# A change to a kernel

A Trainium2 kernel in Tile. Each change is traced through the code before it is run; then its result is given, and at the end why.

## The inputs

From the reference program:

~~~python
kernel_name = 'mk_conv_preact_d2_conv_nhwc512_b660c7'
def setup_inputs(seed: int = 0):
    np.random.seed(seed)
    _w = jnp.asarray
    def _rec_inputs():
        import jax
        import jax.numpy as jnp
        _gk = jax.random.key(seed)
        x = -0.0002928 + 1 * jax.random.normal(jax.random.fold_in(_gk, 1), (8, 32, 32, 512), jnp.float32)
        return x
    x = _rec_inputs()
    def _L0_conv_setup():
        import jax, jax.numpy as jnp
        import numpy as np
        DIM = 512
        HEAD_DIM = 32
        NUM_HEADS = DIM // HEAD_DIM
        SCALE = HEAD_DIM ** (-0.5)
        key = jax.random.key(seed)
        k1, k2, k3 = jax.random.split(key, 3)
        B, H, W, C = (8, 32, 32, DIM)
        x = jax.random.normal(k1, (B, H, W, C), dtype=jnp.float32)
        w_qkv = jax.random.normal(k2, (C, 3 * C), dtype=jnp.float32) * C ** (-0.5)
        w_proj = jax.random.normal(k3, (C, C), dtype=jnp.float32) * C ** (-0.5)
        b_proj = jnp.zeros((C,), dtype=jnp.float32)
        return {'x': x, 'w_qkv': w_qkv, 'w_proj': w_proj, 'b_proj': b_proj}
    _L0_conv_all = _L0_conv_setup()
    _L0_conv_in = {k: v for k, v in _L0_conv_all.items() if k in ('w_qkv', 'w_proj', 'b_proj', )}
    del _L0_conv_all
    def _L1_conv_setup():
        import jax, jax.numpy as jnp
        import numpy as np
        NUM_HEADS = 4
        KEY_DIM = 128
        def rel_to_abs(rel):
            B, heads, L, ww, dim = rel.shape
            flat = rel.reshape(B, heads, L, ww * (2 * ww - 1))[:, :, :, ww - 1:-1]
            return flat.reshape(B, heads, L, ww, 2 * (ww - 1))[..., :ww]
        def relative_logits(pos_q, pos_emb_w, pos_emb_h):
            q_w = jnp.transpose(pos_q, (0, 3, 1, 2, 4))
            rel_w = jnp.einsum('bhxyd,dr->bhxyr', q_w, pos_emb_w)
            rel_w = rel_to_abs(rel_w)
            q_h = jnp.transpose(pos_q, (0, 3, 2, 1, 4))
            rel_h = jnp.einsum('bhyxd,dr->bhyxr', q_h, pos_emb_h)
            rel_h = rel_to_abs(rel_h)
            rel_h = jnp.transpose(rel_h, (0, 1, 3, 2, 4))
            return rel_w[:, :, :, :, None, :] + rel_h[:, :, :, :, :, None]
        key = jax.random.key(seed)
        ks = jax.random.split(key, 7)
        B, H, W, C = (8, 32, 32, 512)
        emb = NUM_HEADS * KEY_DIM
        stddev = KEY_DIM ** (-0.5)
        return {'x': jax.random.normal(ks[0], (B, H, W, C), jnp.float32), 'Wq': jax.random.normal(ks[1], (C, emb), jnp.float32) * 0.02, 'Wk': jax.random.normal(ks[2], (C, emb), jnp.float32) * 0.02, 'Wv': jax.random.normal(ks[3], (C, emb), jnp.float32) * 0.02, 'Wo': jax.random.normal(ks[4], (emb, emb), jnp.float32) * 0.02, 'pos_emb_w': jax.random.normal(ks[5], (KEY_DIM, 2 * W - 1), jnp.float32) * stddev, 'pos_emb_h': jax.random.normal(ks[6], (KEY_DIM, 2 * H - 1), jnp.float32) * stddev}
    _L1_conv_all = _L1_conv_setup()
    _L1_conv_in = {k: v for k, v in _L1_conv_all.items() if k in ('Wq', 'Wk', 'Wv', 'Wo', 'pos_emb_w', 'pos_emb_h', )}
    del _L1_conv_all
    return {
        "x": x,
        "L0_conv_w_qkv": _L0_conv_in["w_qkv"],
        "L0_conv_w_proj": _L0_conv_in["w_proj"],
        "L0_conv_b_proj": _L0_conv_in["b_proj"],
        "L1_conv_Wq": _L1_conv_in["Wq"],
        "L1_conv_Wk": _L1_conv_in["Wk"],
        "L1_conv_Wv": _L1_conv_in["Wv"],
        "L1_conv_Wo": _L1_conv_in["Wo"],
        "L1_conv_pos_emb_w": _L1_conv_in["pos_emb_w"],
        "L1_conv_pos_emb_h": _L1_conv_in["pos_emb_h"],
    }
~~~

## The kernel

This version passes the check below. Parts that the changes do not touch are left out, as marked.

~~~python
import math
from contextlib import ExitStack, nullcontext
import concourse.bass as bass
import concourse.tile as tile
from concourse import mybir
from concourse.masks import make_identity
from concourse._compat import with_exitstack
F32 = mybir.dt.float32
BF16 = mybir.dt.bfloat16
I32 = mybir.dt.int32
AF = mybir.ActivationFunctionType
ALU = mybir.AluOpType
AX = mybir.AxisListType
PSUM = bass.MemoryType.PSUM
P = 128
# ... lines 16 to 18 left out
BLOCKS = 8
# ... lines 20 to 35 left out
):
    nc = tc.nc
    B, IH, IW, C = x.shape
    N = IH * IW
    CC = C // P
    NT = N // P
    NB = 512
    NH = N // NB
    D0 = 32
    H1, D1 = 4, 128
    HB = P // D0
    xf = x.rearrange("b h w c -> b (h w) c")
    of = out.rearrange("b h w c -> b (h w) c")
    consts = ctx.enter_context(tc.tile_pool(name="consts", bufs=1))
    mem = ctx.enter_context(tc.tile_pool(name="mem", bufs=1))
    small = ctx.enter_context(tc.tile_pool(name="small", bufs=1))
    psum = ctx.enter_context(tc.tile_pool(name="psum", bufs=1, space=PSUM))
    dram = ctx.enter_context(
        tc.tile_pool(name="scratch", bufs=1, space=bass.MemoryType.DRAM)
# ... lines 55 to 63 left out
    def wide_tile(name, shape=None):
        return wide[0][1].tile(shape or [P, NB // P, NB], F32, tag="ps", name=name, bufs=1)
    open_wide()
    def block(name, shape=None, dtype=F32):
        return mem.tile(shape or [P, CC, N], dtype, tag="block", name=name, bufs=BLOCKS)
    def chunks(block):
        return [block[:, i, :] for i in range(CC)]
    def bank(name, shape=None):
        return psum.tile(shape or [P, NB], F32, tag="bank", name=name, bufs=3)
# ... lines 73 to 95 left out
    mvs = [consts.tile([P, 32], F32, tag=f"mv{i}", name=f"mv{i}") for i in range(2)]
    for t in mvs:
        nc.gpsimd.memset(t, 0.0)
    n_checks = B * (CC + H1) * NH
# ... lines 100 to 102 left out
    HC, HN = CC // 2, NB // 2
# ... lines 104 to 106 left out
    class Matrix:
# ... lines 108 to 114 left out
        def add_up(self, engines, store, keep=False):
# ... lines 116 to 121 left out
            ):
                engine = engines[i]
                with tc.issue_after(last_form[0].ins) if engine is nc.vector else nullcontext():
# ... lines 125 to 139 left out
    ORDER = [0, 5, 1, 4, 6, 2, 3]
    FIRST_TWO, LAST_FIVE, LAST_ALONE = [0, 1], [5, 4, 6, 2, 3], [5, 6, 4, 3, 2]
    class Stream:
        def __init__(self, plan):
# ... lines 144 to 149 left out
            for _ in ORDER:
                self.ahead()
        def load(self, n, i):
            with tc.issue_after(self.behind.ins) if self.behind is not None else nullcontext():
                self.fetch(n, i)
        def fetch(self, n, i):
# ... lines 156 to 165 left out
            elif rows:
                for c in range(HC):
                    t = mem.tile([P, HN], F32, tag="w", name=f"w_{m.name}_{n}_{i}_{c}", bufs=16)
                    nc.sync.dma_start(t, src[:, c, :])
                    got.append(t)
            else:
                t = mem.tile([P, HC, P], F32, tag="w", name=f"w_{m.name}_{n}_{i}", bufs=16)
# ... lines 173 to 178 left out
        def take(self, i):
            got = self.tiles.pop((self.at, i)) if self.plan[self.at][2] else self.tiles[self.at, i]
            return got
        def ahead(self):
# ... lines 183 to 186 left out
            if use is not None:
                self.load(*use)
        def hold(self):
            self.held = True
            return
            yield
        def release(self):
            if self.waiting:
                self.waiting -= 1
                self.held = False
                self.ahead()
                self.held = self.waiting > 0
    put = [None]
    def put_away(xT, name):
        kept = []
        for cc in range(len(xT)):
            d = dram.tile([P, N], F32, tag="kept", name=f"d_{name}_{cc}", bufs=4 * CC)
            put[0] = nc.sync.dma_start(d, xT[cc])
            kept.append(d)
        return kept
    def fetch(kept, x):
        xT = chunks(x)
        for cc in range(CC):
            nc.sync.dma_start(xT[cc], kept[cc])
        return xT
    def by_blocks(dram_rows, at):
        return dram_rows.rearrange("(t j) c -> j t c", j=32)[:, :, at : at + 32]
    def load_blocks(b, cc, h):
        xs = mem.tile([P, NB // 32, 32], F32, tag="row", name=f"xs_{b}_{cc}_{h}", bufs=3)
        for a in range(P // 32):
            nc.sync.dma_start(
                xs[32 * a : 32 * a + 32],
                by_blocks(xf[b, h * NB : (h + 1) * NB, :], cc * P + 32 * a),
            )
        return xs.rearrange("p t i -> p (t i)")
    def statistics(st, xT, cc, name):
        for h in range(NH):
            look_at(st, xT[cc][:, h * NB : (h + 1) * NB], cc, h, name)
    def look_at(st, half, cc, h, name):
        if "mv" not in st:
            st["mv"] = mvs[0]
            mvs.reverse()
        if h == 0:
            st["st"] = small.tile([P, NH, 6], F32, tag=f"st{name[0]}", name=f"st_{name}_{cc}", bufs=1)
        s = st["st"]
# ... lines 232 to 237 stand in the diff
        )
    def group_norm(st, xT, name, after=None, behind=None, out=None, apart=False):
        mv = st.pop("mv")
        def averages(out, src, tag):
            total = small.tile([P, 2], F32, tag=f"total{tag}", name=f"total{tag}_{name}")
            nc.vector.tensor_reduce(
                total, src.rearrange("p (g k) -> p g k", k=GROUP_CHANNELS), axis=AX.X, op=ALU.add
            )
            nc.vector.tensor_scalar(
                out.rearrange("p (g k) -> p g k", k=GROUP_CHANNELS),
                total.unsqueeze(2).to_broadcast([P, 2, GROUP_CHANNELS]),
                1.0 / GROUP_CHANNELS,
                None,
                op0=ALU.mult,
            )
        turned = small.tile([P, 32], F32, tag="turned", name=f"turned_{name}")
        with tc.issue_after(after().ins) if after is not None else nullcontext():
            nc.vector.transpose(turned, mv)
        avg = small.tile([P, 2, 32], F32, tag="avg", name=f"avg_{name}")
        averages(avg[:, 0, :], turned, 0)
        nc.vector.tensor_sub(turned, turned, avg[:, 0, :])
        nc.vector.tensor_mul(turned, turned, turned)
        averages(avg[:, 1, :], turned, 1)
        back = small.tile([P, 2, 32], F32, tag="back", name=f"back_{name}")
        nc.vector.transpose(back.rearrange("p a c -> p (a c)"), avg.rearrange("p a c -> p (a c)"))
        mean = back[:, 0, :CC]
        var = small.tile([P, CC], F32, tag="var", name=f"var_{name}")
        nc.vector.scalar_tensor_tensor(
            var, back[:, 0, CC : 2 * CC], GN_EPS, back[:, 1, :CC], op0=ALU.add, op1=ALU.add
        )
        if apart:
            yield 0
        rstd = small.tile([P, CC], F32, tag="rstd", name=f"rstd_{name}")
        nc.gpsimd.tensor_tensor(rstd, var, neg_half, op=ALU.pow)
        yield 0
        for cc in range(CC):
            with tc.issue_after(behind().ins) if behind is not None else nullcontext():
                nc.vector.tensor_scalar(
                    xT[cc] if out is None else out[cc],
                    xT[cc],
                    mean[:, cc : cc + 1],
                    rstd[:, cc : cc + 1],
                    op0=ALU.subtract,
                    op1=ALU.mult,
                )
            if cc % 2 or apart:
                yield 0
    in_place = [False]
    behind_sums = [False]
    begun = [None]
    half_done = [None]
    reader = [None]
    summed = [None]
    beside_norm = [False]
    added = [None]
    exps = [None]
    def by_columns(out, weights, moving, start, stop, open_sum=False):
        for g in range(P // 32):
            columns = slice(32 * g, 32 * g + 32)
            ins = nc.tensor.matmul(
                out[columns, :],
                weights[:, columns],
                moving,
                start=start,
                stop=stop,
                skip_group_check=open_sum,
            )
            if in_place[0]:
                tc.keep_in_program_order(ins)
        in_place[0] = False
    def forming(x, name, room=None, behind=None, into=None):
        a11, a12 = x[:, :HC, :NB], x[:, HC:, :NB]
        a21, a22 = x[:, :HC, NB:], x[:, HC:, NB:]
        if room is not None:
            s1, s2, s4 = [room[:, i, :].rearrange("p (c n) -> p c n", n=NB) for i in range(3)]
        else:
            s1, s2, s4 = [
                mem.tile([P, HC, NB], F32, tag=f"form{i}", name=f"f{i}_{name}", bufs=1)
                for i in (1, 2, 4)
            ]
        fs = [a11, a12, s4, a22, s1, s2, a21]
        if into is not None:
            into.extend(fs)
        for i, (op, out, one, other) in enumerate((
            (nc.vector.tensor_add, s1, a21, a22),
            (nc.vector.tensor_sub, s2, s1, a11),
            (nc.vector.tensor_sub, a21, a11, a21),
            (nc.vector.tensor_sub, s4, a12, s2),
        )):
            late = None
            if behind is not None:
                late = behind[i] if isinstance(behind, tuple) else behind
                late = late() if late is not None else None
            with tc.issue_after(late.ins) if late is not None else nullcontext():
                last_form[0] = op(out, one, other)
            yield 0
# ... lines 334 to 340 left out
    def snapshot(tag, name):
        return mem.tile([P, NB], F32, tag=tag, name=name, bufs=3 if tag == "e1" else 2)
    def taken(fs, u, rows):
        def product(out, i, start):
# ... lines 345 to 349 left out
                for t in range(2):
                    for c in range(HC):
                        by_columns(
                            out[:, t * HN : (t + 1) * HN],
                            f[:, c, (2 * u + t) * P : (2 * u + t + 1) * P],
                            w[c],
                            start and c == 0 and t == 0,
                            c == HC - 1,
                            True,
                        )
            stream.ahead()
        return product
    def seven(fs, u, rows, sink, name, hook=None):
        product = taken(fs, u, rows)
        x = bank(f"x_{name}")
        product(x, 0, True)
        p1 = snapshot("e1", f"p1_{name}")
        nc.scalar.copy(p1, x)
        yield HC
        y = bank(f"y_{name}")
        product(y, 5, True)
        a = snapshot("es1", f"a_{name}")
        reader[0] = begun[0] = nc.vector.tensor_add(a, y, p1)
        sink.early(p1, a)
        yield HC
        product(x, 1, False)
        sink.c11(x)
        yield HC
        product(y, 4, False)
        b = snapshot("es1", f"b_{name}")
        reader[0] = half_done[0] = nc.vector.tensor_add(b, y, p1)
        sink.middle(b)
        yield HC
        z = bank(f"z_{name}")
        product(z, 6, True)
        p7 = snapshot("e1", f"p7_{name}")
        nc.scalar.copy(p7, z)
        yield HC
        product(y, 2, False)
        sink.c12(y, p1)
        if hook is not None:
# ... lines 391 to 397 stand in the diff
        product = taken(fs, u, False)
        x = bank(f"x_{name}")
        product(x, 0, True)
        p1 = snapshot("e1", f"p1_{name}")
        nc.scalar.copy(p1, x)
        yield HC
        product(x, 1, False)
        sink.c11(x)
        yield HC
        return p1
    def five_last(fs, u, sink, name, p1):
        product = taken(fs, u, False)
        y = bank(f"y_{name}")
        product(y, 5, True)
        a = snapshot("es1", f"a_{name}")
        reader[0] = begun[0] = nc.vector.tensor_add(a, y, p1)
        sink.early(p1, a)
        yield HC
        product(y, 4, False)
        b = snapshot("es1", f"b_{name}")
        reader[0] = half_done[0] = nc.vector.tensor_add(b, y, p1)
        sink.middle(b)
        yield HC
        z = bank(f"z_{name}")
        product(z, 6, True)
        p7 = snapshot("e1", f"p7_{name}")
        nc.scalar.copy(p7, z)
        yield HC
        product(y, 2, False)
        sink.c12(y, p1)
        yield HC
        product(z, 3, False)
        sink.c21(z, a)
        sink.c22(b, p7)
        yield HC
    def five_alone(fs, u, sink, name, p1):
        product = taken(fs, u, False)
        y = bank(f"y_{name}")
        in_place[0] = True
        product(y, 5, True)
        a = snapshot("es1", f"a_{name}")
        begun[0] = nc.vector.tensor_add(a, y, p1)
        sink.early(p1, a)
# ... lines 441 to 451 left out
        sink.middle(b)
# ... lines 453 to 455 left out
        sink.c21(z, a)
        sink.c22(b, p7)
# ... lines 458 to 460 left out
        sink.c12(y, p1)
# ... lines 462 to 464 left out
    ):
# ... lines 466 to 472 left out
                for i in range(4):
                    stream.at = base + i % 2
                    if i == 0:
                        in_place[0] = True
                    behind_sums[0] = i > 1
                    yield next(parts[i % 2])
                behind_sums[0] = False
                for part in parts:
                    try:
                        next(part)
                    except StopIteration as end:
                        p1s.append(end.value)
                return
            for u in range(2):
                stream.unit(m, False, u)
                p1s.append((yield from two_first(early, u, sinks[u], f"{name}_{u}")))
        def beside(u):
            if u == 0:
                yield from sums
                return
            with tc.issue_after(begun[0].ins):
                done(0)
            yield 0
        begin, rest = (3, five_alone) if in_turn else (2, five_last)
        ahead = (next(sums) for _ in range(begin))
        if first is not None:
            ahead = chain(at_once(lambda: run(first)), ahead)
        yield from woven(products(), ahead, 0, 1)
        for u in range(2):
            stream.unit(m, False, u)
            yield from woven(rest(fs, u, sinks[u], f"{name}_{u}", p1s[u]), beside(u), 0, 1)
        done(1)
    class Plain:
        def __init__(self, dst, shape=lambda t: t):
            self.dst, self.shape = dst, shape
        def early(self, p1, a):
            pass
        def middle(self, b):
            pass
        def c11(self, x):
            nc.scalar.copy(self.dst[0][0], self.shape(x))
# ... lines 514 to 520 stand in the diff
    class Onto:
        def __init__(self, dst, bias=None, then=lambda n, h: None):
            self.dst, self.bias, self.then = dst, bias, then
        def gather(self, n, h, t):
            part = self.dst[n][h]
            nc.gpsimd.tensor_tensor(part, part, t, op=ALU.add)
        def add(self, n, h, t):
            part = self.dst[n][h]
            if self.bias is None:
                with tc.issue_after(last_form[0].ins) if behind_sums[0] else nullcontext():
                    nc.vector.tensor_add(part, t, part)
            else:
                nc.vector.scalar_tensor_tensor(
                    part, t, self.bias[n], part, op0=ALU.add, op1=ALU.add
                )
            self.then(n, h)
        def early(self, p1, a):
            self.gather(1, 0, p1)
            self.gather(0, 1, a)
        def middle(self, b):
            self.gather(1, 1, b)
        def c11(self, x):
            self.add(0, 0, x)
        def c12(self, y, p1):
            self.add(1, 0, y)
        def c21(self, z, a):
            self.add(0, 1, z)
        def c22(self, b, p7):
            self.add(1, 1, p7)
    def halves(x, u):
        return [[x[n * HC + u][:, h * NB : (h + 1) * NB] for h in range(NH)] for n in range(2)]
    def project_T(fs, m, y, name, units=(0, 1)):
        for u in units:
            stream.unit(m, False, u)
            yield from seven(fs, u, False, Plain(halves(y, u)), f"{name}_{u}")
    def project_rows(fs, m, y, name, hook=None, units=(0, 1)):
        for u in units:
            dst = [
                [y[:, h * (NT // 2) + 2 * u :, n * HN : (n + 1) * HN][:, :2] for h in range(NH)]
                for n in range(2)
            ]
            stream.unit(m, True, u)
            yield from seven(
# ... lines 564 to 566 left out
                Plain(dst, lambda t: t.rearrange("p (t n) -> p t n", n=HN)),
# ... lines 568 to 570 left out
    def normalise(dst, acc_sums, name, engine=nc.gpsimd):
        su = mem.tile([P, NB], F32, tag="rec", name=f"su_{name}", bufs=2)
        nc.scalar.copy(su, acc_sums)
        turned = mem.tile([P, NB], F32, tag="rec", name=f"tu_{name}", bufs=2)
        nc.vector.transpose(turned, su)
        few = turned.rearrange("p (t c) -> p t c", c=32)[:, :, 0]
        multiply(dst, few, few, su, name, engine)
    def added_up(out, esum, name):
        turned = mem.tile([P, NB], F32, tag="rec", name=f"tu_{name}", bufs=2)
# ... lines 580 to 583 left out
    def few_tile(name, n=1):
        return mem.tile([P, n, NB // 32], F32, tag=f"few{n}", name=name, bufs=3 if n == 1 else 1)
    def normalise_few(dst, few, name, engine=nc.gpsimd):
        su = mem.tile([P, NB], F32, tag="rec", name=f"su_{name}", bufs=2)
        multiply(dst, few, few_tile(f"sp_{name}")[:, 0, :], su, name, engine)
    def multiply(dst, few, spare, su, name, engine):
        rec = few_tile(f"rc_{name}")[:, 0, :]
        nc.vector.reciprocal(rec, few)
        at = check_at[0]
# ... lines 593 to 607 left out
        engine.tensor_tensor(dst, dst, su, op=ALU.mult)
    e_room = mem.tile([P, 3, HB, NB], F32, tag="e0", name="e_room", bufs=1)
    turn, sum_at = [0, 1], [2]
    def attention_0(q, k, v, b, blocks=range(NT)):
        steps = [(m, h, j) for m in (0, 2, 1, 3) for h in range(NH) for j in blocks]
        state = {}
        def front(m, h, j):
# ... lines 615 to 627 left out
            at = turn.pop(0)
# ... lines 629 to 636 left out
        def back(m, h, j, e):
            name = f"0_{b}_{m}_{h}_{j}"
            if j == blocks[0]:
                state["acc"] = psum.tile([P, NB], F32, tag="acc", name=f"acc_{name}", bufs=1)
# ... lines 641 to 653 left out
            if j != blocks[0]:
                with tc.issue_after(reader[0].ins) if beside_norm[0] else nullcontext():
# ... lines 656 to 662 left out
            su = psum.tile([P, NB], F32, tag="acc", name=f"sums_{name}", bufs=1)
# ... lines 664 to 673 left out
        for at in steps:
            if "ended" in state:
                finish(*state.pop("ended"))
            e = front(*at)
            if pending is not None:
                back(*pending)
            pending = (*at, e)
            yield 2
        back(*pending)
        yield 1
        finish(*state.pop("ended"))
    def position_logits(q, turned, pos, b):
# ... lines 686 to 690 left out
        for t in range(IW // (2 * G)):
# ... lines 692 to 716 left out
            for _ in range(1 if b == B - 1 else 2):
                yield 0
    class Seeds:
# ... lines 720 to 747 left out
        def load(self, i):
            if i >= H1 * NH * NT:
                return
            group, j = divmod(i, NT)
            h, c = divmod(group, NH)
# ... lines 753 to 755 left out
            if j == 0:
                to = self.columns[group] = mem.tile(
# ... lines 758 to 761 left out
            to = self.rows[i] = self.room[:, at // NH, (at % NH) * NB : (at % NH + 1) * NB]
# ... lines 763 to 765 left out
        def bring(self, to, rows):
            with tc.issue_after(self.last.ins) if self.last is not None else nullcontext():
                self.last = nc.sync.dma_start(to, rows)
        def add_up(self, upto):
            while self.summed < min(upto + 1, H1 * NH * NT):
# ... lines 771 to 775 left out
        def put(self, i, ps):
            self.add_up(i)
            rows = self.rows.pop(i)
            with tc.issue_after(exps[0].ins):
# ... lines 780 to 782 left out
    def attention_1(q, k, v, seeds, b, beside=0, final=False):
        steps = [(h, c, j) for h in range(H1) for c in range(NH) for j in range(NT)]
# ... lines 785 to 809 left out
        def front(i, h, c, j):
            name = f"1_{b}_{h}_{c}_{j}"
            ps = scores.pop(i)
# ... lines 813 to 815 left out
            e = mem.tile([P, NB], F32, tag="e1", name=f"e_{name}", bufs=3)
            with tc.issue_after(seeds.copied.ins):
                exps[0] = nc.scalar.activation(e, ps, AF.Exp, scale=1.0 / math.sqrt(D1))
            return e
        def back(h, c, j, e):
            name = f"1_{b}_{h}_{c}_{j}"
            aside = (h * NH + c + 1) * NT <= beside
# ... lines 823 to 826 left out
            with tc.issue_after(scored[0].ins):
# ... lines 828 to 834 left out
            if j == 1:
                state["esum"] = (
                    mem.tile([P, NB], F32, tag="es1", name=f"es_{name}", bufs=2)
# ... lines 838 to 845 left out
            with tc.issue_after(seeds.copied.ins):
                nc.scalar.copy(q[:, h, c * NB : (c + 1) * NB], acc)
            state["ended"] = (h, c, state["esum"])
        def finish(h, c, esum):
# ... lines 850 to 856 left out
            ins = nc.tensor.matmul(su, fold_flat, few, start=True, stop=True)
            tc.keep_in_program_order(ins)
# ... lines 859 to 863 left out
        for i, at in enumerate(steps):
# ... lines 865 to 869 left out
            if pending is not None:
                back(*pending)
# ... lines 872 to 874 left out
            if "ended" in state:
                ending = [finish(*state.pop("ended"))]
# ... lines 877 to 883 left out
        back(*pending)
        yield 0
        last = finish(*state.pop("ended"))
        for _ in range(3):
# ... lines 888 to 891 left out
        ends.append(closing())
        state["pool"].__exit__(None, None, None)
        open_wide()
    def load(b, st):
        x = xT = None
        parts = [(cc, h) for cc in range(CC) for h in range(NH)]
        if b > 1:
            yield from load_apart(b, st)
            return
        with tc.issue_after(put[0].ins):
            ahead = [load_blocks(b, *parts[i]) for i in range(2)]
        for i, (cc, h) in enumerate(parts):
            xs = ahead.pop(0)
            if i + 2 < len(parts):
                ahead.append(load_blocks(b, *parts[i + 2]))
            if h == 0:
                yield 0
            if x is None:
                x = block(f"x0T_{b}")
                xT = chunks(x)
            nc.vector.transpose(xT[cc][:, h * NB : (h + 1) * NB], xs)
            if h == NH - 1:
                statistics(st, xT, cc, f"0_{b}")
        yield 0
        st["kept"] = put_away(xT, f"0_{b}")
        yield from group_norm(st, xT, f"0_{b}")
        fs = st["xn"] = []
        done, read = lambda: summed[0], lambda: half_done[0]
        sums = st["sums0"] = forming(x, f"xn0_{b}", behind=(done, read, read, done), into=fs)
        yield next(sums)
        yield 0
        for _ in range(2):
            yield next(sums)
    def turn_ahead(b, st):
        parts = [(cc, h) for cc in range(CC) for h in range(NH)]
        ahead = [load_blocks(b, *parts[0])]
        st["kept"] = [
            dram.tile([P, N], F32, tag="kept", name=f"d_0_{b}_{cc}", bufs=4 * CC) for cc in range(CC)
        ]
        for i, (cc, h) in enumerate(parts):
# ... lines 932 to 938 stand in the diff
        st["x0"] = []
        st["norm0"] = group_norm(st, st["x0"], f"0_{b}", behind=lambda: added[0], apart=True)
        for _ in range(2):
            yield next(st["norm0"])
    def load_apart(b, st):
        x = block(f"x0T_{b}")
        st["x0"].extend(chunks(x))
        for kept, xT in zip(st["kept"], st["x0"]):
            with tc.issue_after(stream.behind.ins):
                nc.sync.dma_start(xT, kept)
            yield 0
        yield from st.pop("norm0")
        late, later_on = lambda: added[0], lambda: begun[0]
        fs = st["xn"] = []
        sums = st["sums0"] = forming(x, f"xn0_{b}", behind=(late, late, late, later_on), into=fs)
        for _ in range(3):
            yield next(sums)
    def load_first(st):
        rows = block("x_rows", [P, NT, C])
        for t in range(NT):
            queue = nc.scalar if t % 2 else nc.sync
            queue.dma_start(rows[:, t, :], xf[0, t * P : (t + 1) * P, :])
        for m in (WV0, WQ0, WK0):
# ... lines 962 to 967 stand in the diff
                banks = [whole[:, cc, :] for cc in range(CC)]
            else:
                banks = [bank(f"turned_1_{cc}") for cc in range(CC - 1)]
                banks.append(psum.tile([P, NB], F32, tag="acc", name="turned_1", bufs=1))
            for t in range(NT // NH):
                for cc in range(CC):
                    nc.tensor.transpose(
                        banks[cc][:, t * P : (t + 1) * P],
                        rows[:, h * (NT // NH) + t, cc * P : (cc + 1) * P],
                        ident,
                    )
# ... lines 979 to 989 stand in the diff
        st["xn"] = forms(xn, "xn0_0")
    def before_first(st):
        fs = st["xn"]
        st["v"] = block("v0_0", [P, NT, C])
        yield from project_rows(fs, WV0, st["v"], "v0_0", units=(0,))
        st["q0"] = block("q0_0")
        st["q"] = chunks(st["q0"])
        st["k"] = chunks(block("k0_0"))
        yield from project_T(fs, WQ0, st["q"], "q0_0", (0,))
        yield from project_T(fs, WK0, st["k"], "k0_0", (0,))
    def attention_first(st):
        values = project_rows(st["xn"], WV0, st["v"], "v0_0", units=(1,))
        steps = attention_0(st["q"], st["k"], st["v"], 0, [0, 1, 4, 5, 2, 3, 6, 7])
        for at, cost in enumerate(steps):
            if at < NT // 2:
                for _ in range(2):
                    next(values, None)
            yield cost
    def rest_of_first(st):
        fs = st.pop("xn")
        yield from project_T(fs, WQ0, st["q"], "q0_0", (1,))
        yield from project_T(fs, WK0, st["k"], "k0_0", (1,))
    def before_0(b, st, hook=None):
        fs = st["xn"]
        st["q0"] = block(f"q0_{b}")
        st["q"] = chunks(st["q0"])
        yield from woven(
            project_T(fs, WQ0, st["q"], f"q0_{b}"),
            chain(ends.pop() if ends else (), st.pop("sums0", ())),
            0,
            2 * len(ORDER),
            (0, 2),
        )
        st["k"] = chunks(block(f"k0_{b}"))
        yield from project_T(fs, WK0, st["k"], f"k0_{b}", (0,) if b == 1 else (0, 1))
        st["v"] = block(f"v0_{b}", [P, NT, C])
        yield from project_rows(fs, WV0, st["v"], f"v0_{b}", hook)
    def other_keys(b, st):
        yield from project_T(st["xn"], WK0, st["k"], f"k0_{b}", (1,))
    def after_0(b, st, hook=None):
        x = st["x1"] = block(f"x1T_{b}")
        xT = fetch(st["kept"], x)
# ... lines 1032 to 1035 left out
        def done(u):
            def look(u=u):
                for n in range(2):
                    statistics(st, xT, n * HC + u, f"1_{b}")
            if b == B - 1 and u:
# ... lines 1041 to 1048 left out
        fs = st.pop("ao0")
# ... lines 1050 to 1053 left out
    def norm_1(b, st, after=None, behind=None):
        xT = chunks(st["x1"])
        if "look" in st:
            with tc.issue_after(begun[0].ins):
                st.pop("look")()
        st["kept"] = put_away(xT, f"1_{b}")
        yield from group_norm(st, xT, f"1_{b}", after, behind)
    def sums_1(b, st):
        fs = st["xn1"] = []
        done = lambda: summed[0]
        sums = st["sums1"] = forming(
            st.pop("x1"), f"xn1_{b}", behind=(done, done, done, lambda: half_done[0]), into=fs
        )
        for _ in range(2):
            yield next(sums)
    def second(b, st):
        if "xn1" in st:
            fs, sums = st.pop("xn1"), st.pop("sums1")
        else:
            fs, sums = forms(st.pop("x1"), f"xn1_{b}"), iter(())
        q = st["ao"] = block(f"q1_{b}")
        turned = block(f"turned_{b}")
        def turn_over(u):
            for m in (u, u + HC):
                for h in range(NH):
                    with tc.issue_after(exps[0].ins):
                        nc.scalar.copy(
                            turned[:, m, :].rearrange("p (y h x) -> p h y x", h=NH, y=IW)[:, h],
# ... lines 1082 to 1086 left out
        yield from woven(queries(0), sums, 0, len(ORDER), (0, 3))
        yield from woven(queries(1), turn_over(0), 1, 1)
# ... lines 1089 to 1091 left out
        keys_and_values = chain(
# ... lines 1093 to 1098 left out
        def begin_spread():
            seeds.append(Seeds(pos, b, block(f"slots_{b}") if b == B - 1 else None))
            yield 0
        yield from woven(
            keys_and_values, chain(turn_over(1), position_logits(q, turned, pos, b), begin_spread()), 0, 1
# ... lines 1104 to 1108 left out
    def after_1(b, st, hook=None):
        fs = st.pop("ao1")
        xT = fetch(st["kept"], block(f"x2T_{b}"))
# ... lines 1112 to 1117 left out
    def put_out(b, st, xT, u):
        def put(n, h):
            m = n * HC + u
            ot = mem.tile([P, NB], F32, tag="row", name=f"ot_{b}_{m}_{h}", bufs=3)
            late = b == B - 2
            with tc.issue_after(added[0].ins) if late else nullcontext():
                nc.vector.transpose(ot, xT[m][:, h * NB : (h + 1) * NB])
            ot = ot.rearrange("p (t i) -> p t i", i=32)
            for a in range(P // 32):
                queue = nc.scalar if b == B - 1 and a % 2 else nc.sync
# ... lines 1128 to 1133 left out
        return put_later if b == B - 2 else put
    def late_output(st):
        for put in st.pop("late"):
            put()
            yield 0
    def after_last(b, st):
        x = st["ao"]
        xT = fetch(st["kept"], block(f"x2T_{b}"))
        sinks = [Onto(halves(xT, u), then=put_out(b, st, xT, u)) for u in range(2)]
        run(
            in_two_parts(
                x, WO, sinks, f"wo_{b}", behind=(None, None, None, lambda: begun[0]), in_turn=True,
                first=ends.pop(),
            )
        )
    def woven(main, side, start, gap, places=(0,)):
        for at, cost in enumerate(main):
            if at >= start and (at - start) % gap in places:
                cost += next(side, 0)
            yield cost
        yield from side
    def run(part):
        for _ in part:
            pass
    def side_by_side(first, rest, total, alone=0):
        steps = CC * NH * NT + 1 - alone
        done = 0
        at = -alone
        for _ in first:
            at += 1
            while done * steps < total * at:
                cost = next(rest, None)
# ... lines 1166 to 1169 left out
        run(rest)
# ... lines 1171 to 1174 left out
    def chain(*parts):
        for part in parts:
            yield from part
# ... lines 1178 to 1185 left out
    def later(part, *args):
        yield from part(*args)
    PRODUCT = 2 * len(ORDER) * HC
# ... lines 1189 to 1192 left out
    def units(m, rows=False):
        return [(m, rows, u, ORDER) for u in range(2)]
# ... lines 1195 to 1197 left out
    plan = [(m, m is WV0, u, ORDER) for u in range(2) for m in (WV0, WQ0, WK0)]
    for b in range(B + 1):
# ... lines 1200 to 1207 left out
        if b + 1 < B:
            plan += FIRST if b else units(WQ0) + units(WK0)[:1] + units(WV0, True)
    plan += in_parts(WO, LAST_ALONE)
    states = [{} for _ in range(B)]
    ends = []
    load_first(states[0])
# ... lines 1214 to 1219 left out
        yield 0
    def other_sums():
        for m in (WP, WQ1, WK1, WV1, WO):
            m.fetch(nc.gpsimd)
            m.add_up([nc.gpsimd] * 4, nc.gpsimd)
            yield 0
    run(woven(before_first(states[0]), key_sums(), 3, 1))
    for b in range(B + 1):
        rest, total = [], 0
        s = [None] * 2 + states + [None] * 2
        past, last, here, coming = s[b : b + 4]
        incoming = load(b + 1, coming) if coming is not None else iter(())
        def forms_0(b=b, st=here):
            st["ao0"] = forms(st["q0"], f"ao0_{b}")
        def forms_0_apart(b=b, st=here):
            st["ao0"] = yield from forming(st["q0"], f"ao0_{b}", behind=lambda: added[0])
        def forms_past(b=b, st=past):
            forms_1(b - 2, st)
        if last is not None:
            if past is not None:
                norm = norm_1(
                    b - 1,
                    last,
                    after=lambda: half_done[0],
                    behind=lambda: (summed if here is not None else reader)[0],
                )
                if coming is not None:
                    norm = chain(norm, later(sums_1, b - 1, last))
            else:
                norm = norm_1(b - 1, last, after=lambda: summed[0], behind=lambda: begun[0])
            first = after_0(b - 1, last, forms_past if past is not None else None)
            if ends:
                first = woven(first, ends.pop(), 0, 1)
            rest.append(first if past is not None else with_norm(first))
            total += PRODUCT
            if past is not None:
                rest.append(with_norm(woven(later(after_1, b - 2, past), norm, 3, 14, (0, 3, 6, 8, 9))))
                total += PRODUCT
            else:
                rest.append(chain(woven(other_keys(b, here), norm, 1, 1), marked()))
# ... lines 1260 to 1267 stand in the diff
            attention = later(
                lambda st, steps: attention_1(
                    *st.pop("at"), steps, here is None
                ),
                last,
                H1 * NT if shared else 0,
            )
            if shared:
                attention = woven(
                    (int(at < H1 * NT) for at, _ in enumerate(attention)),
                    forms_0_apart(),
                    H1 * NT + NT + 5,
                    NT,
                    (0, 1),
                )
                total += H1 * NT
            if here is None:
                incoming = later(late_output, past)
            if here is not None and coming is not None:
                rest.append(woven(attention, incoming, 3, 8, (0, 4)))
            else:
                rest.append(woven(attention, incoming, 4, 5))
        else:
            rest.append(woven(rest_of_first(here), incoming, 0, 1))
# ... lines 1292 to 1297 stand in the diff
            side_by_side(attention_first(here), chain(*rest), total, NT // 2)
        elif here is not None:
            side_by_side(attention_0(here["q"], here["k"], here["v"], b), chain(*rest), total)
        else:
            run(chain(*rest))
    after_last(B - 1, states[B - 1])
    close_wide()
    worst = small.tile([P, 1], F32, tag="worst", name="worst")
    with tc.issue_after(begun[0].ins):
        nc.vector.tensor_reduce(worst, checks, axis=AX.X, op=ALU.max)
    bad = small.tile([P, 1], F32, tag="bad", name="bad")
    nc.vector.tensor_scalar(bad, worst, SUM_BOUND, None, op0=ALU.is_gt)
    pool = ctx.enter_context(tc.tile_pool(name="verdict_room", bufs=1, space=PSUM))
    pf = pool.tile([P, 1], F32, tag="pf", name="pf", bufs=1)[:D0]
    nc.tensor.matmul(pf, ones, bad, start=True, stop=True)
    nc.vector.tensor_copy(flag[:D0], pf)
def both_paths(tc: tile.TileContext, *args: bass.AP):
    with tc.tile_pool(name="verdict", bufs=1) as verdict:
        flag = verdict.tile([P, 1], I32, tag="flag", name="flag")
        quick_path(tc, *args, flag)
        bad = tc.nc.values_load(flag[0:1, 0:1], min_val=0, max_val=P)
        with tc.If(bad > 0):
            general_path(tc, *args)
@with_exitstack
def general_path(
    ctx: ExitStack,
    tc: tile.TileContext,
    x: bass.AP,
    w_qkv: bass.AP,
    w_proj: bass.AP,
    b_proj: bass.AP,
    Wq: bass.AP,
    Wk: bass.AP,
    Wv: bass.AP,
    Wo: bass.AP,
    pos_w: bass.AP,
    pos_h: bass.AP,
    out: bass.AP,
):
    nc = tc.nc
    B, IH, IW, C = x.shape
    N = IH * IW
    CC = C // P
    NT = N // P
    NB = 512
    NH = N // NB
    H0, D0 = 16, 32
    H1, D1 = 4, 128
    HB = P // D0
    xf = x.rearrange("b h w c -> b (h w) c")
    of = out.rearrange("b h w c -> b (h w) c")
    consts = ctx.enter_context(tc.tile_pool(name="g_consts", bufs=1))
    big = ctx.enter_context(tc.tile_pool(name="g_big", bufs=5))
    work = ctx.enter_context(tc.tile_pool(name="g_work", bufs=2))
    small = ctx.enter_context(tc.tile_pool(name="g_small", bufs=4))
# ... lines 1353 to 1355 left out
    def load_weight(w, name, chunks=1):
        t = consts.tile([P, CC, w.shape[1]], F32, tag=name, name=name)
        src = w.rearrange("(cc p) n -> p cc n", p=P)
        n = w.shape[1] // chunks
# ... lines 1360 to 1400 left out
    def evacuate(dst, src, scale=None):
        turn[0] ^= 1
        if turn[0]:
            if scale is None:
                nc.scalar.copy(dst, src)
            else:
                nc.scalar.mul(dst, src, scale)
        elif scale is None:
            nc.vector.tensor_copy(dst, src)
        else:
            nc.vector.tensor_scalar_mul(dst, src, scale)
    def load_transposed(b):
        xT = big.tile([P, CC, N], F32, tag="big", name="g_xT")
# ... lines 1414 to 1429 left out
    def group_norm(xT, name):
        mv = small.tile([P, CC, 2], F32, tag="mv", name=f"mv_{name}")
        for cc in range(CC):
            st = small.tile([P, NH, 6], F32, tag="st", name=f"st_{name}_{cc}")
            for h in range(NH):
                nc.vector.bn_stats(st[:, h, :], xT[:, cc, h * NB : (h + 1) * NB])
            nc.vector.bn_aggr(mv[:, cc, :], st.rearrange("p h s -> p (h s)"))
        pm = ps_a.tile([P, CC], F32, tag="pa", name=f"pm_{name}")
        nc.tensor.matmul(pm, gavg, mv[:, :, 0], start=True, stop=True)
        mean = small.tile([P, CC], F32, tag="mean", name=f"mean_{name}")
        nc.vector.tensor_copy(mean, pm)
        off = small.tile([P, CC], F32, tag="off", name=f"off_{name}")
        nc.vector.tensor_sub(off, mv[:, :, 0], mean)
        nc.vector.tensor_mul(off, off, off)
        nc.vector.tensor_add(off, off, mv[:, :, 1])
        pv = ps_a.tile([P, CC], F32, tag="pa", name=f"pv_{name}")
        nc.tensor.matmul(pv, gavg, off, start=True, stop=True)
        var = small.tile([P, CC], F32, tag="var", name=f"var_{name}")
        nc.vector.tensor_scalar_add(var, pv, GN_EPS)
        rstd = small.tile([P, CC], F32, tag="rstd", name=f"rstd_{name}")
        nc.gpsimd.tensor_tensor(rstd, var, neg_half, op=ALU.pow)
        xn = big.tile([P, CC, N], F32, tag="big", name=f"xn_{name}")
        for cc in range(CC):
            nc.vector.tensor_scalar(
                xn[:, cc, :],
                xT[:, cc, :],
                mean[:, cc : cc + 1],
                rstd[:, cc : cc + 1],
# ... lines 1458 to 1461 left out
    def project_T(xn, w, col0, name, scale=None):
        yT = big.tile([P, CC, N], F32, tag="big", name=name)
        for m in range(CC):
            for h in range(NH):
# ... lines 1466 to 1490 left out
    def softmax_rows(ps, rsum, name):
        nmax = small.tile([P, 1], F32, tag="nmax", name=f"nmax_{name}")
# ... lines 1493 to 1496 left out
    def transpose_rows(e, dst, name):
        for g in range(NT // 4):
# ... lines 1499 to 1502 left out
            evacuate(dst[:, 4 * g : 4 * g + 4, :], pt)
    def attention_0(qT, kT, v, b):
# ... lines 1505 to 1507 left out
        def front(m, it, p):
            name = f"0_g_{m}_{it}_{p}"
            if p == 0:
                state[m, it] = (
                    small.tile([P, HB], F32, tag="rsum", name=f"rs_{name}"),
# ... lines 1513 to 1516 left out
            for h in range(NH):
# ... lines 1518 to 1530 left out
        def back(m, it, p, es):
# ... lines 1532 to 1550 left out
            rinv = small.tile([P, HB], F32, tag="rinv", name=f"ri_{name}")
# ... lines 1552 to 1561 left out
        for at in pairs:
            es = front(*at)
            if pending is not None:
                back(*pending)
            pending = (*at, es)
        back(*pending)
# ... lines 1568 to 1601 left out
    def attention_1(qT, kT, v, posT, b):
        aoT = big.tile([P, CC, N], F32, tag="big", name=f"ao1_g")
        QT = 2
        steps = [(h, it) for h in range(H1) for it in range(NT)]
        state = {}
        def front(h, it):
            name = f"1_g_{h}_{it}"
            if it % QT == 0:
                state[h, it // QT] = (
                    small.tile([P, QT], F32, tag="rsum", name=f"rs_{name}"),
# ... lines 1612 to 1616 left out
            for k in range(NH):
# ... lines 1618 to 1626 left out
        def back(h, it, e):
# ... lines 1628 to 1642 left out
            rinv = small.tile([P, QT], F32, tag="rinv", name=f"ri_{name}")
# ... lines 1644 to 1655 left out
        for at in steps:
            e = front(*at)
            if pending is not None:
                back(*pending)
            pending = (*at, e)
        back(*pending)
        return aoT
    def one_batch(b):
        xT = load_transposed(b)
# ... lines 1665 to 1669 left out
        for m in range(CC):
            for h in range(NH):
# ... lines 1672 to 1708 left out
    with tc.For_i(0, B, 1) as i:
# ... lines 1710 to 1722 left out
def kernel(**inputs):
# ... lines 1724 to 1728 left out
    for name in _INS:
        a = np.ascontiguousarray(inputs[name])
        arrays[f"in_{name}"] = a
        args.append(
            nc.dram_tensor(f"in_{name}", a.shape, mybir.dt.from_np(a.dtype), kind="ExternalInput").ap()
        )
    args.append(nc.dram_tensor("out_0", arrays["in_x"].shape, F32, kind="ExternalOutput").ap())
# ... lines 1736 to 1739 left out
~~~

## The check

Each version is built for the chip and then run in the instruction-level simulator with its race detector on. The run must end, and the outputs must be finite and agree with the reference within bounds. A version can fail by a data race, a semaphore race, a deadlock, NaN or inf, wrong values, a read of memory that it has not written, or a refusal by the build. The simulator fills memory that was never written with NaN and refuses most reads of bytes that still belong to an earlier tile. Tile gives a tile its slot at its first write; tiles of one tag take their slots in the order in which the code first writes them, while other ready work may be reordered; a deadlock over slots is found when the kernel is built. The race detector takes semaphore waits and drains, with what follows from them, as order. Queue order serves between TensorE's matmuls and transposes, except in the row-tile case below; on another engine it does not order a compute instruction's write after an earlier compute instruction's read, whatever the distance. It also counts as data races, when nothing orders them, two engines on one PSUM bank and 32-partition quadrant, reads included; two matmuls from different row tiles of one tiling mode into one bank and quadrant; and two Pool instructions in which different Q7 cores both read or both write the same 16 partitions, the cores being counted from each operand's start partition. A wait on an engine's compute instruction covers its earlier compute instructions. Most reads of SBUF or PSUM bytes last written under another tensor's name are refused, padding included.

## Change 1, to the kernel above

~~~diff
--- before.py
+++ after.py
@@ -232,6 +232,8 @@
         nc.vector.bn_stats(s[:, h, :], half)
         if h < NH - 1:
             return
+        aggregate(st, s, cc)
+    def aggregate(st, s, cc):
         nc.vector.bn_aggr(
             st["mv"][:, : 2 * CC].rearrange("p (s c) -> p c s", c=CC)[:, cc, :],
             s.rearrange("p h s -> p (h s)"),
@@ -391,7 +393,7 @@
             hook()
         yield HC
         product(z, 3, False)
-        sink.c21(z, a)
+        reader[0] = sink.c21(z, a) or reader[0]
         sink.c22(b, p7)
         yield HC
     def two_first(fs, u, sink, name):
@@ -514,7 +516,7 @@
         def c12(self, y, p1):
             nc.vector.tensor_add(self.dst[1][0], self.shape(y), self.shape(p1))
         def c21(self, z, a):
-            nc.vector.tensor_add(self.dst[0][1], self.shape(z), self.shape(a))
+            return nc.vector.tensor_add(self.dst[0][1], self.shape(z), self.shape(a))
         def c22(self, b, p7):
             s = self.shape
             nc.gpsimd.tensor_tensor(self.dst[1][1], s(b), s(p7), op=ALU.add)
@@ -932,7 +934,8 @@
             if i + 1 < len(parts):
                 ahead.append(load_blocks(b, *parts[i + 1]))
             t = mem.tile([P, NB], F32, tag="row", name=f"xt_{b}_{cc}_{h}", bufs=3)
-            nc.vector.transpose(t, ahead.pop(0))
+            with tc.issue_after(reader[0].ins):
+                nc.vector.transpose(t, ahead.pop(0))
             look_at(st, t, cc, h, f"0_{b}")
             nc.sync.dma_start(st["kept"][cc][:, h * NB : (h + 1) * NB], t)
             yield 0
@@ -962,6 +965,9 @@
             m.fetch(nc.sync)
         x = block("x0T_0")
         xT = chunks(x)
+        looks = mem.tile([P, NB], F32, tag="row", name="looks", bufs=3)
+        looks = looks[:, : CC * NH * 6].rearrange("p (c h s) -> p c h s", c=CC, s=6)
+        looks = [looks[:, cc] for cc in range(CC)]
         for h in range(NH):
             if h == 0:
                 whole = wide_tile("turned_0")
@@ -979,11 +985,14 @@
             for cc in (0, 2, 1, 3):
                 part = xT[cc][:, h * NB : (h + 1) * NB]
                 nc.scalar.copy(part, banks[cc])
+                nc.vector.bn_stats(looks[cc][:, h, :], banks[cc])
         idle = wide_tile("idle")
         for t in range(6):
             nc.tensor.matmul(idle[:, t % CC, :], ident, rows[:, t, :], start=True, stop=True)
+        st["mv"] = mvs[0]
+        mvs.reverse()
         for cc in (0, 2, 1, 3):
-            statistics(st, xT, cc, "0_0")
+            aggregate(st, looks[cc], cc)
         st["kept"] = put_away(xT, "0_0")
         xn = block("xn0_0")
         run(group_norm(st, xT, "0_0", out=chunks(xn)))
@@ -1260,8 +1269,6 @@
                 total += PRODUCT // 2
             rest.append(later(second, b - 1, last))
             total += SECOND
-            if coming is not None:
-                rest = [woven(chain(*rest), later(turn_ahead, b + 1, coming), 3, 6)]
             if past is not None and coming is not None:
                 total -= 1
             shared = here is not None and coming is None
@@ -1292,6 +1299,9 @@
             total += PRODUCT
         if coming is not None:
             before = later(before_0, b + 1, coming, forms_0 if last is not None else None)
+            if b + 2 < B:
+                n = len(ORDER)
+                before = woven(before, later(turn_ahead, b + 2, states[b + 2]), n - 1, n, (0, 4))
             rest.append(before if last is not None else woven(before, other_sums(), 2, 7))
             total += 3 * PRODUCT - PRODUCT // 2
         if b == 0:
~~~

### Trace

1. The diff, hunk by hunk.
 - `look_at` hands its `bn_aggr` to a new `aggregate(st, s, cc)`.
 - `seven` stores the result of `sink.c21` in `reader[0]`.
 - `Plain.c21` returns its VectorE add.
 - `turn_ahead` puts its transpose under `tc.issue_after(reader[0].ins)`; tag `row`.
 - `load_first` takes a tile `looks`, tag `row`, viewed as [P, 4, 2, 6].
 - `load_first` adds `bn_stats` on each PSUM bank, sets `st["mv"]` by hand and calls `aggregate` in place of `statistics`.
 - The main loop no longer weaves `turn_ahead(b + 1)` into `rest`.
 - The main loop weaves `turn_ahead(b + 2)` into `before_0(b + 1)`. This moves, among others, tags `row`, `kept`, `turned`, `avg`, `back`, `var` and `rstd`.

2. `aggregate` and `looks`. C = 512, so CC = 4 and NH = 2. The slice `: CC * NH * 6` is 48 of 512 columns. `looks[:, cc]` is [P, 2, 6], and its `p h s -> p (h s)` is 12 adjacent values. Are all 12 written before `bn_aggr`? The loop writes `looks[cc][:, h, :]` for h = 0 and 1 and all four cc before any `aggregate`. The columns past 47 are never read. `st["mv"] = mvs[0]` followed by the reverse is what `look_at` did. This closes.

3. The added `bn_stats` on `banks[cc]`. `nc.scalar.copy(part, banks[cc])` on ScalarE is followed by a VectorE read of the same bank. The Trainium skill's PSUM page counts ScalarE-read against VectorE-read on one bank and quadrant as a collision. Does anything order them? Both accesses are of one Tile tensor, and Tile's bank tracking serializes any same-bank pair of two engines within a tensor. The instruction has one PSUM input and an SBUF output, which VectorE may do. `idle` shares the wide slot with `turned_0` and waits for its accessors, the new reads included. Closed by that tracking.

4. `reader[0] = sink.c21(z, a) or reader[0]`. With `Plain` this is a VectorE add, as the earlier values of `reader[0]` are. With `Onto`, `c21` returns None and the old value stays. Is `reader[0]` None when `turn_ahead` first uses it? `before_first` runs `seven` through `project_rows` before the main loop, so it is set. Each such edge points to an instruction traced earlier.

5. Tag `row`, bufs 3, under the moved `turn_ahead`. Trip 0 holds xs0, xs1 and t0. Trip 1 writes xs2 into the slot of xs0, whose only reader is the trip 0 transpose, already traced. It writes t1 into the next slot freed by traced accessors. A middle trip holds xs_i, xs_{i+1} and t_i. Trip 7 loads nothing ahead. Over a yield only one xs has an accessor still to come. Three slots suffice in the printed code.

6. Coverage. Formerly iteration b ≥ 1 ran `turn_ahead(b + 1)`, for batches 2 to 7. Now iterations b = 0 to 5 run `turn_ahead(b + 2)`, again for batches 2 to 7. `load_apart(b)` for b = 2 runs in iteration 1 as `load(b + 1, coming)`. Its `st["kept"]`, `st["x0"]` and `st["norm0"]` exist, since `woven` ends with `yield from side`.

7. Tag `kept`, bufs 16. After `turn_ahead(b + 2)` in a steady iteration, the live tiles are those of 0_{b+2}, 0_{b+1}, 0_b and 1_{b-1}, four each: 16. The next `put_away` is that of 1_b, in `norm_1`, after `after_0` has fetched 0_b. So at most 16 are live in code order.

8. Now the tail of `turn_ahead`: `st["norm0"] = group_norm(..., apart=True)` and two `next` calls. The first runs through `turned`, `avg`, `back` and `var` to `if apart: yield 0`. The second writes `rstd` and yields. What is still to be read? `mean = back[:, 0, :CC]` and `rstd` are read by `nc.vector.tensor_scalar(...)` for each cc, and those are traced only when `load_apart` reaches `yield from st.pop("norm0")`. So `back_0_{b+2}` and `rstd_0_{b+2}` keep their slots until then.

9. How many slots are there? `small.tile([P, 2, 32], F32, tag="back", name=...)` gives no bufs, and `small` is `bufs=1`. The tags `"back"` and `"rstd"` carry no batch or layer, so every `group_norm` in `quick_path` shares one slot of each. Does another `group_norm` come between steps 8's halves?

10. Run by hand. Iteration 0: `before` is `before_0(1)` woven with `turn_ahead(2)`, started at step 6. It is drained within the iteration, so `back_0_2` and `rstd_0_2` are written and still awaited. Iteration 1: here = 1, last = 0, past = None, coming = 2. `norm = norm_1(0, ...)` goes into `rest` with `woven(other_keys(b, here), norm, 1, 1)`. After it come `second(0)`, then `woven(attention, incoming, ...)`, where `incoming` is `load(2)`, which is `load_apart(2)`. So `norm_1(0)` writes `back_1_0` and `rstd_1_0` before the readers of `back_0_2` are traced.

11. Could the scheduler simply run the batch 2 readers first? The write of `back_1_0` needs the one `back` slot, freed only by the four `tensor_scalar` of batch 2. Those read `x0T_2`, tag `block`, first written in `load_apart(2)`. Blocks are first written in code order, and `q1_0` and `turned_0` from `second(0)` precede `x0T_2`. `q1_0` is projected from the forms of `x1`, which `norm_1(0)` normalises with `back_1_0` and `rstd_1_0`. So `back_1_0` waits for batch 2's normalisation, that for `x0T_2`, that for `q1_0`, and that for `back_1_0`. The cycle is closed on every schedule.

12. Was the old place free of this? It wove `turn_ahead` from step 3 with gap 6. Eight parts put the norm's two steps at about 51 and 57, past the after-products (about 28 steps) that carry `norm_1`. `load_apart` followed with no `group_norm` between. The move puts a whole `norm_1` between the two halves. Later iterations repeat the crossing: iteration 2 has `norm_1(1)` between the halves of `norm0` for batch 3.

13. Weighing. The PSUM reads, the statistics, the `row` slots and the `kept` tiles close. The single `back` slot, and `rstd` likewise, is held by batch b+2's suspended normalisation while `norm_1(b)` of the next iteration must have it. That wait is circular and certain, and it would be met when Tile allocates slots at build, before any data is computed. The forecast is a deadlock over slots.

Verdict before the run: it deadlocks (chance of passing: 4 in 100).

### Result

The version deadlocked.

~~~text
DeadlockException: Deadlock detected!
Tile back_1_0_3079 (needed by I-3080, InstStreamTranspose from kernel.py::264) is waiting for a slot of tag 'back' of pool 'small' (bufs=1); all of that tag's slots are held by back_0_2_2631.
Tile w_k1_18_1_3442 (needed by I-3443, InstDMACopy from kernel.py::173) is waiting for a slot of tag 'w' of pool 'mem' (bufs=16); all of that tag's slots are held by w_k1_18_0_3401, w_k1_18_5_3429, w_q1_16_0_3028, w_q1_16_1_3108, w_q1_16_2_3178, w_q1_16_3_3189, w_q1_16_4_3121, w_q1_16_5_3056, w_q1_16_6_3151, w_q1_17_0_3226, w_q1_17_1_3266, w_q1_17_2_3347, w_q1_17_3_3373, w_q1_17_4_3293, w_q1_17_5_3254, w_q1_17_6_3335.
Tile acc_0_1_1_1_0_5099 (needed by I-5100, InstMatmult from kernel.py::647) is waiting for a slot of tag 'acc' of pool 'psum' (bufs=1); all of that tag's slots are held by sums_0_1_1_0_5075.
If the tiles on a line above must be live at the same time, raise bufs= for their tag or give some of them another tag.
  line 1746, in kernel: with tile.TileContext(nc) as tc:
~~~

## Trying a fix

Steps 8 to 11 found it: `back_1_0`, first written by the transpose of I-3080, needs the single `back` slot that `back_0_2` holds. Norm state must not span `norm_1`; `turn_ahead` can leave the norm unstarted, `mvs` keeping its statistics without extra space.

~~~diff
--- before.py
+++ after.py
@@ -942,6 +942,4 @@
         st["x0"] = []
         st["norm0"] = group_norm(st, st["x0"], f"0_{b}", behind=lambda: added[0], apart=True)
-        for _ in range(2):
-            yield next(st["norm0"])
     def load_apart(b, st):
         x = block(f"x0T_{b}")
~~~

The whole norm now starts in `load_apart`, after `norm_1` is drained, so `back` and `rstd` are never held across it. The two `mv` tiles alternate: one keeps the coming batch's statistics, the other serves `norm_1`. `load_apart` grows from 11 to 13 steps, about 16 weaving places being available. The remaining risk is a second deadlock, over `w`, `acc` or `block`, in left-out lines; the other two waits printed look downstream. Chance of passing: 77 in 100.

The patched version passed the check.

The pass bears out that starting the norm in `load_apart` breaks the cycle: a cure that keeps the moved transposes and statistics. It gives up the early norm front. It was not run on a chip. "Norm state must not span `norm_1`" is too strong: the `mv` statistics still span it, safely while at most two are pending. "About 16 weaving places" guesses at left-out yields of `attention_1`.

## Why change 1 failed

A tile's slot comes free only after its last access. A generator that pauses before tracing that access can therefore hold the slot against code of the same tag traced meanwhile, and raising the distance between the halves can make the hold longer. The hold is a deadlock only when the pending readers themselves depend on the write that waits for the slot: here batch 2's normalisation, by step 11, comes behind work that needs `back_1_0`. Before the change, `turn_ahead(b + 1)` was woven into `rest` of the same iteration, from step 3 with gap 6, so its norm steps came likely after `norm_1`, and `load_apart` followed.

On a chip. The build stops while the instructions are being ordered, so no program exists and nothing reaches a chip.

The trace in hindsight. The forecast was right. Steps 8 to 11 decided it, and the message bears out the hold on `back`. Step 11's ordering of the `block` tiles is argued from code order, and the message prints no `block` line, so that link stays likely. Step 12's positions, about 51 and 57 against 28, rest partly on left-out lines. The trace's second hold, on `rstd`, is not in the message; the patched version removes it together with the first, so no run tested it alone. The pass of the patched version agrees with the closures of the PSUM reads, `row` and `kept` in steps 3, 5 and 7, as far as the simulator goes.

To carry over. When a change moves a generator that pauses between writing a tile and reading it, list every tile live across the pause and check whether these, together with the tiles of the same tag that other code writes and holds at one time meanwhile, exceed the tag's slots. With `bufs=1` one such write is enough. Then check whether the paused reader depends, through data, slots or ordering, on the write that has to wait: if it does, the wait is circular.
